# A change to a kernel

A Trainium2 kernel in Tile for eight cores. Each change is traced through the code before it is run; then its result is given, and at the end why.

## The inputs

From the reference program:

~~~python
kernel_name = 'mk_vit_tower_cls_d1_tok_img1024_r4_862aa5'
~~~

The reference program's inputs, by name, type and shape, before any split over the cores:

~~~text
x: bfloat16 [64, 3, 224, 224]
cls_tok: bfloat16 [1, 1, 256]
L0_tok_W_embed: bfloat16 [768, 256]
L0_tok_b_embed: bfloat16 [256]
L0_tok_pos_embed: bfloat16 [1, 196, 256]
L0_attn_W_qkv: bfloat16 [768, 256]
L0_attn_b_qkv: bfloat16 [768]
L0_attn_W_proj: bfloat16 [256, 256]
L0_attn_b_proj: bfloat16 [256]
L0_attn_proj_mat: bfloat16 [64, 16]
L0_ffn_gate_w: bfloat16 [256, 32]
L0_ffn_gate_b: bfloat16 [32]
L0_ffn_w1: bfloat16 [32, 256, 1024]
L0_ffn_b1: bfloat16 [32, 1024]
L0_ffn_w2: bfloat16 [32, 1024, 256]
L0_ffn_b2: bfloat16 [32, 256]
~~~

## The kernel

This version passes the check below. Parts that the changes do not touch are left out, as marked.

~~~python
from contextlib import ExitStack
import numpy as np
import ml_dtypes
import concourse.bass as bass
import concourse.tile as tile
from concourse import mybir
from concourse.replica_groups import get_cc_xor_peer_info
BF = mybir.dt.bfloat16
F32 = mybir.dt.float32
F16 = mybir.dt.float16
U32 = mybir.dt.uint32
ALU = mybir.AluOpType
ACT = mybir.ActivationFunctionType
AX = mybir.AxisListType
NT = 13
TOK = 1576
RPC = 128 * NT
EARLY = 6
CAP = 946
BIG = 100000.0
IMG = 197
ALL8 = ("core_a", "core_b", "hbm")
def input_shard_spec():
    return {
        "x": (ALL8, None, None, None),
        "L0_ffn_w1": (ALL8, None, None),
        "L0_ffn_b1": (ALL8, None),
        "L0_ffn_w2": (ALL8, None, None),
        "L0_ffn_b2": (ALL8, None),
    }
def _pairs():
    res = []
    for i in range(NT):
        n = min(128, TOK - i * 128)
        for b in range(8):
            lo = max(0, b * IMG - i * 128)
            hi = min(n, (b + 1) * IMG - i * 128)
            if hi > lo:
                res.append((i, b, lo, hi))
    return res
def _pack(nc, pool, name, parts, dt, eng):
    arr = np.ascontiguousarray(np.concatenate([p.reshape(128, -1) for p in parts.values()], axis=1))
    d = nc.inline_tensor(arr, name=name + "_c")
    t = pool.tile(list(arr.shape), dt, name=name)
# ... lines 45 to 55 left out
    def __init__(self, banks):
        self.free = {}
        self.busy = {}
        self.banks = {k: [(0.0, b) for b in v] for k, v in banks.items()}
        self.jobs = []
        self.end = 0.0
        self.seq = 0
    def spawn(self, gen, prio, ready=None):
        job = [self.end + 0.2 if ready is None else ready, prio, self.seq, gen, None]
        self.seq += 1
        job[4] = next(gen)
        self.jobs.append(job)
    def alloc(self, kind):
        lst = self.banks[kind]
        k = min(range(len(lst)), key=lambda z: lst[z][0])
        return lst.pop(k)[1]
    def release(self, kind, bank):
        self.banks[kind].append((self.end + 0.15, bank))
    def run(self):
        while self.jobs:
            best = None
            for job in self.jobs:
                eng, cost, kind, cond = job[4]
                if cond is not None and not cond():
                    continue
                start = max(self.free.get(eng, 0.0), job[0])
                if kind is not None:
                    if not self.banks[kind]:
                        continue
                    start = max(start, min(t for t, _ in self.banks[kind]))
                key = (round(start / 0.15), job[1], job[2])
                if best is None or key < best[0]:
                    best = (key, start, job)
            _, start, job = best
            eng, cost = job[4][0], job[4][1]
            self.end = start + cost
            self.free[eng] = self.end
            self.busy[eng] = self.busy.get(eng, 0.0) + cost
            end = self.end
            try:
                job[4] = next(job[3])
                job[0] = end + (0.13 if job[4][0] == eng else 0.2)
            except StopIteration:
                self.jobs.remove(job)
def kernel(tc, ins, outs):
# ... lines 101 to 105 left out
    xg = nc.dram_tensor("xg", [8, RPC, 256], BF)
    rret = nc.dram_tensor("rret", [32 * 1024, 256], BF)
    addd = nc.dram_tensor("addd", [2, IMG, 256], BF)
# ... lines 109 to 128 left out
    def row(v):
        return np.tile(np.asarray(v, np.float32), (128, 1))
    with (
        tc.sbuf_pool(name="const", bufs=1) as cp,
        tc.sbuf_pool(name="big", bufs=1) as bigp,
    ):
        es = ExitStack()
# ... lines 136 to 139 left out
        banks = [psb.tile([128, 512], F32, name=f"bank{j}") for j in range(8)]
        for t in banks:
            nc.vector.memset(t[:], 0.0)
        order = _Order({"m": banks[0:7]})
        kvb = banks[7][:, 0:272].rearrange("p (a b) -> p a b", b=34)
        xs = bigp.tile([97, TOK, 16], BF, name="xs", offset=0)
        we = ep.tile([97, 8, 256], BF, name="we")
        addt = ep.tile([128, NT, 256], BF, name="addt")
        xsi = xs[:, :, :].rearrange("p (b t) x -> p b (t x)", b=8)
        wev = ins["L0_tok_W_embed"].rearrange("(q s m) e -> s q m e", s=2, m=8)
        def load_image(b, parts=(0, 1), engs=None):
            for s in parts:
                for c in range(3):
                    p0 = s * 48 + c * 16
                    src = ins["x"][b, c].rearrange("(h y) w -> y h w", y=16)[:, :, 8 * s : 224]
                    dst = xsi[p0 : p0 + 16, b, 16:].rearrange("p (h w) -> p h w", w=224)[:, :, 0 : 224 - 8 * s]
                    (engs or nc.sync).dma_start(out=dst, in_=src)
        af = addd[:, :, :].rearrange("b t e -> (b t) e")
        def load_add(i):
            n = min(128, TOK - i * 128)
            o = (i * 128) % IMG
            nc.sync.dma_start(out=addt[:n, i, :], in_=af[o : o + n])
# ... lines 162 to 170 left out
        wqn = ep.tile([128, 6, 256], BF, name="wqn")
# ... lines 172 to 176 left out
        pmn = cp.tile([64, 16], BF, name="pmn")
        nc.gpsimd.dma_start(out=pmn[:], in_=ins["L0_attn_proj_mat"][:, :])
        bn = cp.tile([38, 128], BF, name="bn")
        nc.gpsimd.dma_start(out=bn[0:32], in_=ins["L0_ffn_b1"].rearrange("e (f p) -> (e f) p", p=128))
        nc.gpsimd.dma_start(out=bn[32:38], in_=ins["L0_attn_b_qkv"].rearrange("(o p) -> o p", p=128))
        cf = _pack(nc, cp, "cff", {
            "pm4": pm4m, "half": np.stack([np.arange(128) < 64, np.arange(128) >= 64], axis=1).astype(np.float32),
            "vmask": vm, "iota32": row(np.arange(32)), "tokid": tokid_n, "srcoff": row(np.arange(8) * RPC),
            "thr": row(np.tile(np.arange(3) * 128.0 + 640.5, 4)),
            "below": row([1.0 if c < me else 0.0 for me in range(8) for c in range(8)])}, F32, nc.gpsimd)
        bvb = cp.tile([128, 256], BF, name="bvb")
# ... lines 188 to 190 left out
        bpb = cp.tile([128, 256], BF, name="bpb")
        nc.gpsimd.dma_start(out=bpb[:], in_=ins["L0_attn_b_proj"].rearrange("(o e) -> o e", o=1).broadcast_to([128, 256]))
        wpn = ep.tile([128, 2, 256], BF, name="wpn")
        nc.gpsimd.dma_start(out=wpn[:], in_=ins["L0_attn_W_proj"].rearrange("(o p) d -> p o d", p=128))
        gbb = cp.tile([128, 32], BF, name="gbb")
        nc.gpsimd.dma_start(out=gbb[:], in_=ins["L0_ffn_gate_b"].rearrange("(o e) -> o e", o=1).broadcast_to([128, 32]))
        gw = cp.tile([128, 2, 32], BF, name="gw")
# ... lines 198 to 209 left out
        mask = cp.tile([128, 8], F32, name="mask")
        nc.vector.tensor_copy(mask[:], below[:, bass.ds(pid_v * 8, 8)])
        onesm = cp.tile([128, 128], BF, name="onesm")
        nc.vector.memset(onesm[:], 1.0)
        eps4 = cp.tile([128, 1], F32, name="eps4")
        nc.vector.memset(eps4[:], 1e-4)
        eps6 = cp.tile([128, 1], F32, name="eps6")
        nc.vector.memset(eps6[:], 1e-6)
        mhalf = cp.tile([128, 1], F32, name="mhalf")
        nc.vector.memset(mhalf[:], -0.5)
        one1 = cp.tile([128, 1], F32, name="one1")
        nc.vector.memset(one1[:], 1.0)
        warm = cp.tile([128, 1], F32, name="warm")
        nc.scalar.activation(warm[:], eps4[:], ACT.Exp)
        wqT = ep.tile([128, 2, 768], BF, name="wqT")
        wpT = cp.tile([128, 2, 256], BF, name="wpT")
        bT = cp.tile([128, 38], F32, name="bT")
        p4 = cp.tile([128, 2, 256], BF, name="p4")
        pmr = ep.tile([64, 8, 16], BF, name="pmr")
        esel2 = ep.tile([128, 2, 4, 256], BF, name="esel2")
# ... lines 230 to 271 left out
        h2 = cp.tile([128, NT, 256], F32, name="h2")
        h = h2
        qpT = ep.tile([128, 8, RPC], BF, name="qpT")
        attnT = ep.tile([128, 2, RPC], BF, name="attnT")
        xn2 = cp.tile([128, NT, 256], BF, name="xn2")
        mpk = [ep.tile([128, 128], BF, name=f"mpk{i}") for i in range(6)]
        for t in mpk:
            nc.gpsimd.memset(t[:], 0.0)
        kvs = [ep.tile([128, 8, 34], BF, name=f"kvs{i}") for i in range(2)]
        for t in kvs:
            nc.gpsimd.memset(t[:], 0.0)
        vaug = ep.tile([128, len(pairs), 16, 17], BF, name="vaug")
        nc.gpsimd.tensor_copy(vaug[:, :, :, 16], vmask.rearrange("p (k o) -> p k o", o=1).broadcast_to([128, len(pairs), 16]))
        nc.gpsimd.memset(xn2[:, 12, :], 0.0)
        oh = cp.tile([128, 2, NT, 32], BF, name="oh")
        ohs = cp.tile([128, NT, 32], BF, name="ohs")
        mxv = cp.tile([128, NT, 8], F32, name="mxv")
        mxi = cp.tile([128, NT, 8], U32, name="mxi")
        ei = cp.tile([128, NT, 2], F32, name="ei")
# ... lines 291 to 294 left out
        w1s = bigp.tile([128, 4, 2, 1024], BF, name="w1s", offset=0)
        w2s = bigp.tile([128, 4, 8, 256], BF, name="w2s", offset=16384)
        b2b = bigp.tile([128, 4, 256], BF, name="b2b", offset=32768)
        flags = {}
        state = {"done": 0, "ns": 0, "hold": 0}
        def bf_bank(bank):
            return bank[:, :].bitcast(BF)
        def token_gen(i):
# ... lines 303 to 313 left out
            st = wp.tile([128, 6], F32, name="bsta", bufs=6)
            mv = wp.tile([128, 2], F32, name="bmva", bufs=6)
            rs = wp.tile([128, 2], F32, name="brsa", bufs=6)
# ... lines 317 to 325 left out
            xn = wp.tile([128, 256], BF, name="xn", bufs=6)
# ... lines 327 to 334 left out
            xT = wp.tile([128, 2, 128], BF, name="xT", bufs=6)
# ... lines 336 to 345 left out
            qkT = wp.tile([128, 4, 128], BF, name="qkT", bufs=6)
# ... lines 347 to 350 left out
            mx = wp.tile([128, 2, 2, 8], F32, name="mx", bufs=6)
            mp = mpk[i % 6]
            F = {}
            cnt_ = {"red": 0}
            def reduce_gen(kq, r):
                f = F[kq, r]
                yield ("DVE", 0.6, None, None)
                nc.vector.tensor_reduce(mx[:n, r, kq, :], f[:n].rearrange("p (h f) -> p h f", f=64), AX.X, ALU.max)
                cnt_["red"] += 1
                if kq == 0:
                    order.release("m", f)
# ... lines 362 to 382 left out
            mT = wp.tile([128, 128], BF, name="mT", bufs=6)
# ... lines 384 to 386 left out
            kp = wp.tile([128, 8, 128], BF, name="kp", bufs=6)
            parts = {"n": 0}
            def kexp_gen(r, f):
                yield ("ACT", 0.57, None, None)
                nc.scalar.activation(kp[:n, r * 4 : r * 4 + 4, :].rearrange("p a b -> p (a b)"), f[:n], ACT.Exp, bias=eps4[:n])
                order.release("m", f)
                parts["n"] += 1
                if parts["n"] == 2:
                    state["hold"] -= 1
            def qexp_gen(r, f):
                yield ("ACT", 0.57, None, None)
                nc.scalar.activation(qpT[:, r * 4 : r * 4 + 4, t0 : t0 + n],
                                     f[:].rearrange("p (a t) -> p a t", t=128)[:, :, :n], ACT.Exp, bias=eps4[:])
                order.release("m", f)
                flags["q", i] = flags.get(("q", i), 0) + 1
# ... lines 402 to 441 left out
        def bias_gen(i, n):
            yield ("POOL", 0.62, None, None)
            nc.gpsimd.tensor_tensor(h[:n, i, :], h[:n, i, :], bpb[:n], ALU.add)
            flags["h", i] = True
# ... lines 446 to 459 left out
        def image_gen(b, sub, i):
# ... lines 461 to 472 left out
            den = wp.tile([128, 16], F32, name="den", bufs=4)
# ... lines 474 to 477 left out
            a_ = wp.tile([128, 16, 16], BF, name="attn", bufs=3)
# ... lines 479 to 494 left out
        def proj_gen(i):
# ... lines 496 to 504 left out
            st = wp.tile([128, 6], F32, name="bstb", bufs=4)
            mv = wp.tile([128, 2], F32, name="bmvb", bufs=4)
            rs = wp.tile([128, 1], F32, name="brsb", bufs=4)
# ... lines 508 to 514 left out
            xf = wp.tile([128, 256], F32, name="xf", bufs=3)
# ... lines 516 to 521 left out
            xl = wp.tile([128, 256], BF, name="xl", bufs=3)
# ... lines 523 to 532 left out
            if i in sends:
                a, b = sends[i]
                incs.append(cc.remote_dma_broadcast_einops(xgv[:, :, a:b, :], xn2[:, a:b, :], remote_sem=sem[state["ns"]],
                                                           repeat="R p t f -> S R p t f", exact_deps=True))
                state["ns"] += 1
# ... lines 538 to 543 left out
            xt = wp.tile([128, 4, 128], BF, name="xt2", bufs=3)
# ... lines 545 to 551 left out
            lg = wp.tile([128, 32], F32, name="lg", bufs=3)
# ... lines 553 to 569 left out
        acc = cp.tile([128, NT + 1, 32], BF, name="acc")
        nc.gpsimd.memset(acc[:, 0, :], 0.0)
        neg = cp.tile([128, 128], BF, name="neg")
        nc.gpsimd.memset(neg[:], -1.0)
        state["acc"] = 0
        cntall = cp.tile([128, 8, 64], F32, name="cntall")
        maprx = cp.tile([128, 2, 8, 32], F32, name="maprx")
        with tc.collective(replica_groups=[list(range(8))], shared_outs=[xg[:], cntall[:], maprx[:]], sems=7) as cc:
            sem = cc.sems
            xgv = xg[:].rearrange("r (p t) f -> r p t f", p=128)
            sends = {3: (0, 4), 7: (4, 8), 9: (8, 10), 11: (10, 12)}
            incs = []
            with tc.manual_schedule(engines={mybir.EngineType.PE, mybir.EngineType.Activation, mybir.EngineType.DVE, mybir.EngineType.Pool}):
                for i in range(NT):
                    order.spawn(token_gen(i), i, 2.2 * i)
# ... lines 585 to 597 left out
            with tc.manual_schedule(engines={mybir.EngineType.PE, mybir.EngineType.Activation, mybir.EngineType.DVE, mybir.EngineType.Pool}):
# ... lines 599 to 601 left out
                cnt = rp.tile([128, 64], F32, name="cnt")
                nc.vector.tensor_copy(cnt[:], cps[:, 0:64])
                inc = cc.remote_dma_broadcast_einops(cntall[:], cnt[:], remote_sem=sem[5], repeat="R p e -> S p R e")
                cc.wait_inc(sem[5], inc, acquire=[cntall[:]])
                incs.append(cc.remote_dma_broadcast_einops(xgv[:, :, 12:13, :], xn2[:, 12:13, :], remote_sem=sem[4],
                                                           repeat="R p t f -> S R p t f", exact_deps=True))
                for z, inc in enumerate(incs):
                    cc.wait_inc(sem[z], inc, acquire=[xg[:]])
                cnt1 = rp.tile([128, 32], F32, name="cnt1")
                nc.vector.tensor_scalar(cnt1[:], cnt[:, 0:32], -1.0, None, ALU.add)
                ei4 = rp.tile([128, 2, NT], F32, name="ei4")
                nc.vector.tensor_scalar(ei4[:], ei[:].rearrange("p i k -> p k i"), 4.0, None, ALU.mult)
                wk = rp.tile([128, NT, 2], F32, name="wk")
                dl = rp.tile([128, NT], F32, name="dl")
                nc.vector.tensor_tensor(dl[:], mxv[:, :, 1], mxv[:, :, 0], ALU.subtract)
                ex = rp.tile([128, NT], F32, name="ex")
# ... lines 618 to 620 left out
                tmp = rp.tile([128, 2, NT, 32], F32, name="tmp")
                pkl = rp.tile([128, 2, NT], F32, name="pkl")
                pk = rp.tile([128, 2, NT], F32, name="pk")
                nc.vector.tensor_tensor(tmp[:], pps[:, 0 : NT * 32].rearrange("p (o i e) -> p o i e", o=1, e=32).broadcast_to([128, 2, NT, 32]), oh[:], ALU.mult)
                nc.vector.tensor_reduce(pkl[:], tmp[:], AX.X, ALU.add)
                pks = rp.tile([128, 2, NT], F32, name="pks")
                nc.vector.tensor_copy(pks[:, :, 0:EARLY], pkl[:, :, 0:EARLY])
                nc.vector.tensor_scalar(pks[:, :, EARLY:NT], pkl[:, :, EARLY:NT], -1.0, None, ALU.mult)
                t1 = rp.tile([128, 4, 64], F32, name="t1")
                t2 = rp.tile([128, 2, 64], F32, name="t2")
                t3 = rp.tile([128, 2, 32], F32, name="t3")
                tot = rp.tile([128, 32], F32, name="tot")
                top = rp.tile([128, 32], F32, name="top")
# ... lines 634 to 640 left out
                base = rp.tile([128, 2, 32], F32, name="base")
                tb = rp.tile([128, 32], F32, name="tb")
                ww = rp.tile([128, 2, 32], F32, name="ww")
# ... lines 644 to 653 left out
                slot = rp.tile([128, 2, NT], F32, name="slot")
                pos = rp.tile([128, 2, NT], F32, name="pos")
                drop = rp.tile([128, 2, NT], F32, name="drop")
                hi_ = rp.tile([128, 2, NT], F32, name="hi_")
                lo_ = rp.tile([128, 2, NT], F32, name="lo_")
                eh = rp.tile([128, 2, NT], F32, name="eh")
# ... lines 660 to 670 left out
                nlo = rp.tile([128, 2, NT], F32, name="nlo")
# ... lines 672 to 674 left out
                for z in range(2 * NT):
                    k, i = z // NT, z % NT
                    A = mp.tile([128, 128], F16, name="A", bufs=26)
                    (nc.gpsimd if z % 3 == 1 else nc.vector).tensor_scalar(A[:], iotaa, eh[:, k, i : i + 1], tokid[:, i : i + 1], ALU.is_equal, ALU.mult)
                    B = mp.tile([128, 256], F16, name="B", bufs=26)
                    if z % 13 in (2, 5, 8, 11):
                        D = mp.tile([128, 256], F16, name="D", bufs=10)
# ... lines 682 to 689 left out
                mapl = rp.tile([128, 32, 4, 2], F32, name="mapl")
                nc.vector.tensor_copy(mapl[:, :, :, 0], mps[:, 0:128].rearrange("p (e j) -> p e j", j=4))
                nc.scalar.copy(mapl[:, :, :, 1], mps2[:, 0:128].rearrange("p (e j) -> p e j", j=4))
                inc = cc.remote_dma_broadcast_einops(maprx[:, 0], mapl[:].rearrange("p (s e) j h -> p s (e j h)", s=8), remote_sem=sem[6],
                                                     rearrange="R p S f -> S p R f")
                cc.wait_inc(sem[6], inc, acquire=[maprx[:, 0]])
        es4.close()
        mw = es3.enter_context(tc.sbuf_pool(name="moew", bufs=2))
        fin = rp.tile([128, 7, NT, 256], BF, name="fin")
        with tc.collective(replica_groups=[list(range(8))], shared_outs=[rret[:], fin[:]], sems=15) as cc:
            sem = cc.sems
            nc.vector.scalar_tensor_tensor(maprx[:, 1], maprx[:, 0], 0.5, srcoff.rearrange("p (c o) -> p c o", o=1).broadcast_to([128, 8, 32]),
                                           ALU.is_gt, ALU.mult)
            gs = rp.tile([128, 32], F32, name="gs")
            nc.vector.tensor_reduce(gs[:], maprx[:].rearrange("p z c f -> p f (z c)"), AX.X, ALU.add)
            gidx = rp.tile([128, 32], U32, name="gidx")
# ... lines 706 to 709 left out
            kept = rp.tile([128, 4], F32, name="kept")
            wid = rp.tile([128, 4, 5], U32, name="wid")
            wf = rp.tile([128, 4, 5], F32, name="wf")
            nc.vector.tensor_copy(kept[:], tot[:, bass.ds(pid_v * 4, 4)])
            nc.vector.tensor_scalar(wf[:, :, 0], kept[:], -320.0, 16.0, ALU.add, ALU.max)
            nc.vector.tensor_scalar(wf[:, :, 0], wf[:, :, 0], 320.0, None, ALU.min)
            nc.vector.tensor_scalar(wf[:, :, 1], kept[:], -640.0, 16.0, ALU.add, ALU.max)
            nc.vector.tensor_tensor(wf[:, :, 2:5], kept[:].rearrange("p (e o) -> p e o", o=1).broadcast_to([128, 4, 3]),
                                    thr.rearrange("p (e a) -> p e a", a=3), ALU.is_gt)
            nc.vector.tensor_scalar(wf[:, :, 2:5], wf[:, :, 2:5], 240.0, 16.0, ALU.mult, ALU.add)
            nc.vector.tensor_copy(wid[:], wf[:])
            jf = rp.tile([128, 2, NT], F32, name="jf")
            rk = rp.tile([128, 2, NT], F32, name="rk")
            late = rp.tile([128, 2, NT], F32, name="late")
            ridx = rp.tile([128, 2, NT], U32, name="ridx")
            ridl = rp.tile([128, 2, NT], U32, name="ridl")
            nlate = rp.tile([128, 1], F32, name="nlate")
            nlb = rp.tile([128, 1], BF, name="nlb")
            redo = rp.tile([128, 1], U32, name="redo")
            xgf = xg[:].rearrange("r t f -> (r t) f")
            order = _Order({"m": banks2})
            tiles = ((0, 5), (5, 8))
            def groups(p, e):
                if p == 0:
                    return [(0, 128, None), (128, 384, None), (384, 640, None)] if e == 0 else [(0, 320, None), (320, 640, 5 * e)]
                return [(0, 306, 5 * e + 1)]
            ready = {}
            def gather_gen(m):
                p, e, a = jobs[m]
                xe = mw.tile([128, 256], BF, name="xe", bufs=18)
                yield ("POOL", 0.97, None, lambda: m < 18 or ready.get(("x",) + jobs[m - 18]))
                nc.gpsimd.indirect_dma_start(
                    out=xe[:], out_offset=None, in_=xgf,
                    in_offset=bass.IndirectOffsetOnAxis(ap=gidx[:, e * 8 + a : e * 8 + a + 1], axis=0))
                if a == tiles[p][0]:
                    n = 640 - 256 * p
                    state2[p, e] = (mw.tile([128, 2, n], BF, name=f"xeT{p}", bufs=2), mw.tile([128, 8, n], BF, name=f"hT{p}", bufs=2))
                order.spawn(xt_gen(p, e, a, xe, state2[p, e][0]), 4 * p + e, order.end + 2.3)
                if a == tiles[p][0]:
                    for g in range(len(groups(p, e))):
                        order.spawn(w1_gen(p, e, g, *state2[p, e]), 4 * p + e + 0.1 * (g + 1))
                if m < 31:
                    order.spawn(gather_gen(m + 1), 4 * p + e, order.end)
            def xt_gen(p, e, a, xe, xeT):
                yield ("PE", 0.12, "m", lambda: e < 2 or ready.get(("w1", p, e - 2)))
                bk = order.alloc("m")
                tp = bf_bank(bk)
                for k in range(2):
                    nc.tensor.transpose(tp[:, k * 128 : k * 128 + 128], xe[:, k * 128 : k * 128 + 128], ident)
                yield ("DVE", 0.2, None, None)
                a0 = (a - tiles[p][0]) * 128
                nc.vector.tensor_copy(xeT[:, :, a0 : a0 + 128], tp[:, 0:256].rearrange("p (k t) -> p k t", k=2))
                order.release("m", bk)
                ready["x", p, e, a] = True
            def w1_gen(p, e, g, xeT, hT):
                c0, c1, reg = groups(p, e)[g]
                b0 = tiles[p][0]
                need = range(b0 + c0 // 128, b0 + (c1 + 127) // 128)
                dyn = (lambda ap: ap) if reg is None else (lambda ap: ap.shape_from_register(nc.tensor.shape_register(reg)))
                for f in range(8):
                    yield ("PE", 0.0009 * (c1 - c0), "m", lambda: all(ready.get(("x", p, e, a)) for a in need) and (e < 2 or ready.get(("w2", p, e - 2))) and (reg is None or ready.get(("r", e))))
                    hp = order.alloc("m")
                    for k in range(2):
                        nc.tensor.matmul(dyn(hp[:, 0 : c1 - c0]), lhsT=w1s[:, e, k, f * 128 : f * 128 + 128],
                                         rhs=dyn(xeT[:, k, c0:c1]), start=(k == 0), stop=(k == 1))
                    order.spawn(gelu_gen(p, e, g, f, hp, hT), 4 * p + e)
                if c1 == 640 or p:
                    ready["w1", p, e] = True
            def gelu_gen(p, e, g, f, hp, hT):
                c0, c1 = (0, 384) if p else groups(p, e)[g][0:2]
                yield ("ACT", 0.15 + 0.00083 * (c1 - c0), None, None)
                nc.scalar.activation(hT[:, f, c0:c1], hp[:, 0 : c1 - c0], ACT.Gelu, bias=bT[:, e * 8 + f : e * 8 + f + 1])
                order.release("m", hp)
                ready["h", p, e, g] = ready.get(("h", p, e, g), 0) + 1
                if ready["h", p, e, g] == 8:
                    ready["c", p, e] = 384 if p else c1
                if ready["h", p, e, g] == 8 and g == 0:
                    order.spawn(w2_gen(p, e, hT), 4 * p + e)
            def w2_gen(p, e, hT):
                ye = mw.tile([128, 5 - 2 * p, 256], BF, name=f"ye{p}", bufs=2)
                for a in range(*tiles[p]):
                    yield ("PE", 0.86, "m", lambda: ready.get(("c", p, e), 0) >= (a + 1 - tiles[p][0]) * 128)
                    yp = order.alloc("m")
                    dyn = (lambda ap: ap.shape_from_register(nc.tensor.shape_register(5 * e + a - 3))) if p else (lambda ap: ap)
                    a0 = (a - tiles[p][0]) * 128
                    for f in range(8):
                        nc.tensor.matmul(dyn(yp[:, 0:256]), lhsT=hT[:, f, a0 : a0 + 128],
                                         rhs=dyn(w2s[:, e, f, :]), start=(f == 0), stop=(f == 7))
                    order.spawn(out_gen(p, e, a, yp, ye), 4 * p + e)
                ready["w2", p, e] = True
            def width_gen(e):
                yield ("PE", 2.0, None, None)
                _, vals = nc.values_load_multi_w_load_instructions(wid[0:1, e, :], engines=(mybir.EngineType.PE,), min_val=16, max_val=512,
                    skip_runtime_bounds_check_because="the widths are clamped to 16..320 where they are computed")
                for j0, j1 in ((0, 4), (4, 5)):
                    nc.tensor.move_shape([nc.tensor.shape_register(5 * e + j) for j in range(j0, j1)],
                                         [[(1, vals[j]), (1, 1), (1, 1), (1, 1)] for j in range(j0, j1)])
                ready["r", e] = True
            rinc = {}
            def out_gen(p, e, a, yp, ye):
                yield ("DVE", 0.34, None, None)
                nc.vector.tensor_tensor(ye[:, a - tiles[p][0], :], yp[:, 0:256], b2b[:, e, :], ALU.add)
                order.release("m", yp)
                ready["s", p, e] = ready.get(("s", p, e), 0) + 1
                if a in (1, 4, 6, 7):
                    order.spawn(back_gen(p, e, {1: 0, 4: 2, 6: 5, 7: 7}[a], a + 1, ye), -1)
            def back_gen(p, e, a0, a1, ye):
                yield ("POOL", 0.3, None, None)
                n = 640 - 256 * p
                r0 = p * 32 * 640 + 8 * e * n
                b0 = tiles[p][0]
                m = CAP - 896 if a0 == 7 else 128
                dst = rret[r0 : r0 + 8 * n].rearrange("(j a p) f -> j p a f", j=8, p=128)[:, :m, a0 - b0 : a1 - b0, :]
                rinc[p, e] = rinc.get((p, e), 0) + cc.remote_dma_broadcast_einops(
                    dst, ye[:m, a0 - b0 : a1 - b0, :], remote_sem=sem[4 * p + e], repeat="R p a f -> S R p a f", exact_deps=True)
                if p == 0 and e == 3 and a1 == 5:
                    for z in range(4):
                        cc.wait_inc(sem[z], rinc[0, z], acquire=[rret[z * 8 * 640 : (z + 1) * 8 * 640, :]])
                if p == 1 and e == 1 and a1 == 8:
                    order.spawn(early_gen(0, 7), 20)
                if p == 1 and e == 3 and a1 == 8:
                    order.spawn(early_gen(7, 2 * EARLY), 20)
                    order.spawn(add_gen(), 21, order.end + 9.0)
            def early_gen(lo, hi):
                for m in range(lo, hi):
                    i, k = m // 2, m % 2
                    yield ("POOL", 0.97, None, lambda: ready.get("zero") == 2 and ready.get("ridx"))
                    nc.gpsimd.indirect_dma_start(
                        out=ys[:, k, i, :], out_offset=None, in_=rret[0 : 32 * 640, :],
                        in_offset=bass.IndirectOffsetOnAxis(ap=ridx[:, k, i : i + 1], axis=0), bounds_check=32 * 640 - 1, oob_is_err=False)
            def add_gen():
                for i in range(EARLY):
                    yield ("DVE", 0.9, None, lambda: ready.get(("s", 1, 3)) == 3)
                    add(i)
            def add(i):
                n = min(128, TOK - i * 128)
                for k in range(2):
                    nc.vector.scalar_tensor_tensor(h2[:n, i, :] if k == 0 else ys[:n, 1, i, :], ys[:n, k, i, :], wk[:n, i, k : k + 1],
                                                   h2[:n, i, :], ALU.mult, ALU.add)
            def late_gen():
                yield ("DVE", 0.2, None, None)
                nc.vector.tensor_scalar(jf[:], ei4[:], 0.0625, -0.375, ALU.mult, ALU.add)
                yield ("DVE", 0.2, None, None)
                nc.vector.tensor_scalar(jf[:], jf[:], 12582912.0, -12582912.0, ALU.add, ALU.add)
                yield ("DVE", 0.2, None, None)
                nc.vector.tensor_scalar(jf[:], jf[:], -31.0, None, ALU.mult)
                yield ("DVE", 0.2, None, None)
                nc.vector.scalar_tensor_tensor(jf[:], ei4[:], 2.0, jf[:], ALU.mult, ALU.add)
                yield ("DVE", 0.2, None, None)
                nc.vector.scalar_tensor_tensor(rk[:], jf[:], 640.0, slot[:], ALU.mult, ALU.add)
                yield ("DVE", 0.2, None, None)
                nc.vector.tensor_scalar(late[:], slot[:], 639.5, None, ALU.is_gt)
                yield ("DVE", 0.2, None, None)
                nc.vector.tensor_scalar(jf[:], jf[:], -256.0, 32.0 * 640.0 - 640.0, ALU.mult, ALU.add)
                yield ("DVE", 0.2, None, None)
                nc.vector.tensor_tensor(jf[:], jf[:], late[:], ALU.mult)
                yield ("DVE", 0.2, None, None)
                nc.vector.tensor_tensor(rk[:], rk[:], jf[:], ALU.add)
                yield ("DVE", 0.2, None, None)
                nc.vector.tensor_scalar(jf[:], drop[:], BIG / 1024.0, None, ALU.mult)
                yield ("DVE", 0.2, None, None)
                nc.vector.tensor_tensor(rk[:], rk[:], jf[:], ALU.max)
                yield ("DVE", 0.2, None, None)
                nc.vector.tensor_copy(ridx[:], rk[:])
                yield ("DVE", 0.2, None, None)
                nc.vector.tensor_scalar(jf[:], late[:], -BIG, BIG, ALU.mult, ALU.add)
                yield ("DVE", 0.2, None, None)
                nc.vector.tensor_tensor(rk[:], rk[:], jf[:], ALU.add)
                yield ("DVE", 0.2, None, None)
                nc.vector.tensor_copy(ridl[:], rk[:])
                ready["ridx"] = True
                yield ("DVE", 0.2, None, None)
                nc.vector.scalar_tensor_tensor(jf[:], drop[:], -1.0, late[:], ALU.mult, ALU.add)
                yield ("DVE", 0.2, None, None)
                nc.vector.tensor_scalar(jf[:], jf[:], 0.0, None, ALU.max)
                yield ("DVE", 0.2, None, None)
                nc.vector.tensor_reduce(nlate[:], jf[:, :, 0:EARLY], AX.XY, ALU.add)
                yield ("DVE", 0.2, None, None)
                nc.vector.tensor_copy(nlb[:], nlate[:])
                yield ("PE", 0.1, "m", None)
                bk = order.alloc("m")
                nc.tensor.matmul(bk[:, 0:1], lhsT=onesm[:], rhs=nlb[:], start=True, stop=True)
                yield ("DVE", 0.2, None, None)
                nc.vector.tensor_copy(redo[:], bk[:, 0:1])
                order.release("m", bk)
            ys = bigp.tile([128, 2, NT, 256], BF, name="ys", offset=34816)
            def zero_gen():
                for k in range(2):
                    yield ("DVE", 1.8, None, None)
                    nc.vector.memset(ys[:, k], 0.0)
                    ready["zero"] = ready.get("zero", 0) + 1
            state2 = {}
            jobs = [(p, e, a) for p in range(2) for e in range(4) for a in range(*tiles[p])]
            with tc.manual_schedule(engines={mybir.EngineType.PE, mybir.EngineType.Activation, mybir.EngineType.DVE, mybir.EngineType.Pool}):
                order.spawn(gather_gen(0), 0, 0.0)
                for e in range(4):
                    order.spawn(width_gen(e), 0, (0.0, 2.0, 20.0, 26.0)[e])
                order.spawn(zero_gen(), 19, 20.0)
                order.spawn(late_gen(), 0, 9.0)
                order.run()
            print("ORDER2", order.free, order.busy)
            for e in range(4):
                r0 = 32 * 640 + e * 8 * 384
                cc.wait_inc(sem[4 + e], rinc[1, e], acquire=[rret[r0 : r0 + 8 * 384, :]])
            rrf = rret[:]
            of = out.rearrange("b t e -> (b t) e")
            SP = mybir.EngineType.SP
            def fetch(i, k, late_only=False):
                n = min(128, TOK - i * 128)
                nc.gpsimd.indirect_dma_start(
                    out=ys[:n, k, i, :], out_offset=None, in_=rrf,
                    in_offset=bass.IndirectOffsetOnAxis(ap=(ridl if late_only else ridx)[:n, k, i : i + 1], axis=0), bounds_check=32 * 1024 - 1, oob_is_err=False)
            with tc.manual_schedule(engines={mybir.EngineType.Pool, mybir.EngineType.DVE}):
                again = nc.values_load(redo[0:1, 0:1], engines=(mybir.EngineType.Pool, mybir.EngineType.DVE), min_val=0, max_val=128 * 2 * EARLY)
                with tc.If(again > 0):
                    for i in range(EARLY):
                        nc.vector.memset(ys[:, :, i, :], 0.0)
                        fetch(i, 0, late_only=True)
                        fetch(i, 1)
                        add(i)
                for what, a, b, z in (("send", 0, 2, 0), ("fetch", 6, 8, 0), ("send", 2, 6, 1), ("fetch", 8, 10, 0), ("add", 6, 8, 0), ("send", 6, 8, 2),
                                      ("fetch", 10, 12, 0), ("add", 8, 10, 0), ("send", 8, 10, 3), ("fetch", 12, 13, 0), ("add", 10, 12, 0),
                                      ("send", 10, 12, 4), ("add", 12, 13, 0), ("send", 12, 13, 5)):
                    if what == "fetch":
                        for i in range(a, b):
                            fetch(i, 0)
                            fetch(i, 1)
                    elif what == "add":
                        for i in range(a, b):
                            add(i)
                    else:
                        for arm in tc.SwitchCoreId([mybir.EngineType.Pool, SP], n=128):
                            r = arm.logical % 8
                            if r:
                                peer = get_cc_xor_peer_info(arm.logical, r)
                                cc.remote_dma(fin[:, r - 1, a:b, :], ys[:, 1, a:b, :], remote_sem=sem[8 + z],
                                              pid=peer.peer_pid, routing_id=peer.peer_routing_id, dma_engine_mask=peer.peer_dma_mask)
                                continue
                            total = 0
                            for q in range(1, 8):
                                total += bin(get_cc_xor_peer_info(arm.logical + q, q).peer_dma_mask).count("1")
                            cc.wait_inc(sem[8 + z], total, acquire=[fin[:, :, a:b, :]])
                            for t in range(a, b):
                                m = min(128, TOK - t * 128)
                                nc.sync.dma_start(out=of[t * 128 : t * 128 + m], in_=ys[:m, 1, t, :])
                                nc.sync.dma_start(out=of.rearrange("(c t) f -> t c f", c=8)[t * 128 : t * 128 + m, 1:8, :],
                                                  in_=fin[:m, :, t, :])
        es3.close()
        es2.close()
~~~

## The check

Each version is built for the chip and then run in the instruction-level simulator with its race detector on. The run must end, and the outputs must be finite and agree with the reference within bounds. A version can fail by a data race, a semaphore race, a deadlock, NaN or inf, wrong values, a read of memory that it has not written, or a refusal by the build. The simulator fills memory that was never written with NaN and refuses most reads of bytes that still belong to an earlier tile. Tile gives a tile its slot at its first write; tiles of one tag take their slots in the order in which the code first writes them, while other ready work may be reordered; a deadlock over slots is found when the kernel is built. The race detector takes semaphore waits and drains, with what follows from them, as order. Queue order serves between TensorE's matmuls and transposes, except in the row-tile case below; on another engine it does not order a compute instruction's write after an earlier compute instruction's read, whatever the distance. It also counts as data races, when nothing orders them, two engines on one PSUM bank and 32-partition quadrant, reads included; two matmuls from different row tiles of one tiling mode into one bank and quadrant; and two Pool instructions in which different Q7 cores both read or both write the same 16 partitions, the cores being counted from each operand's start partition. A wait on an engine's compute instruction covers its earlier compute instructions. Most reads of SBUF or PSUM bytes last written under another tensor's name are refused, padding included.

## Change 1, to the kernel above

~~~diff
--- before.py
+++ after.py
@@ -908,9 +908,6 @@
                 order.spawn(late_gen(), 0, 9.0)
                 order.run()
             print("ORDER2", order.free, order.busy)
-            for e in range(4):
-                r0 = 32 * 640 + e * 8 * 384
-                cc.wait_inc(sem[4 + e], rinc[1, e], acquire=[rret[r0 : r0 + 8 * 384, :]])
             rrf = rret[:]
             of = out.rearrange("b t e -> (b t) e")
             SP = mybir.EngineType.SP
@@ -922,12 +919,15 @@
             with tc.manual_schedule(engines={mybir.EngineType.Pool, mybir.EngineType.DVE}):
                 again = nc.values_load(redo[0:1, 0:1], engines=(mybir.EngineType.Pool, mybir.EngineType.DVE), min_val=0, max_val=128 * 2 * EARLY)
                 with tc.If(again > 0):
+                    for e in range(4):
+                        r0 = 32 * 640 + e * 8 * 384
+                        cc.wait_inc(sem[4 + e], rinc[1, e], acquire=[rret[r0 : r0 + 8 * 384, :]])
                     for i in range(EARLY):
                         nc.vector.memset(ys[:, :, i, :], 0.0)
                         fetch(i, 0, late_only=True)
                         fetch(i, 1)
                         add(i)
-                for what, a, b, z in (("send", 0, 2, 0), ("fetch", 6, 8, 0), ("send", 2, 6, 1), ("fetch", 8, 10, 0), ("add", 6, 8, 0), ("send", 6, 8, 2),
+                for what, a, b, z in (("send", 0, 3, 0), ("send", 3, 6, 1), ("fetch", 6, 8, 0), ("fetch", 8, 10, 0), ("add", 6, 8, 0), ("send", 6, 8, 2),
                                       ("fetch", 10, 12, 0), ("add", 8, 10, 0), ("send", 8, 10, 3), ("fetch", 12, 13, 0), ("add", 10, 12, 0),
                                       ("send", 10, 12, 4), ("add", 12, 13, 0), ("send", 12, 13, 5)):
                     if what == "fetch":
~~~

### Trace

1. Hunk 1 deletes the loop of four `cc.wait_inc(sem[4 + e], rinc[1, e], ...)` calls that followed `order.run()`. It concerns semaphores 4..7 and `rret` rows 20480..32767.
Hunk 2a puts the same loop inside `with tc.If(again > 0):`, before the redo work.
Hunk 2b alters the step list: the sends become (0,3) on z=0 and (3,6) on z=1, both ahead of the (6,8) fetch. It touches `ys`, `fin`, `sem[8]` and `sem[9]`.

2. Send ranges. Before: 0..2, 2..6, 6..8, 8..10, 10..12, 12..13. After: 0..3, 3..6, then the same four. The union is still 0..13 with no overlap, so `fin[:, r - 1, a:b, :]` and the output rows are each written once. z still takes 0..5 once each, and sem[8..13] lies within `sems=15`.

3. Does the wait total change with three tiles instead of two? `total` is a sum of bits of `peer_dma_mask` over q = 1..7 and has no term in a or b. One `remote_dma` per peer and per z remains, so the count is consistent.

4. Are tiles 0..5 complete when sent earlier? `add_gen` runs `add(0)`..`add(5)` inside `order.run()`, and `add` with k=1 writes `ys[:n, 1, i, :]`. Both sends follow this and the If, on tracked tiles. Tile 5 is covered by `range(EARLY)`. The earlier send needs no `fetch` result: those write `ys` at i = 6 and above.

5. What did the deleted waits do? In `back_gen`, p=1 gives n=384 and r0 = 20480 + 3072·e. Every peer's `remote_dma_broadcast_einops(..., remote_sem=sem[4 * p + e])` lands in those rows. For p=0 the wait is printed inside `back_gen` (`if p == 0 and e == 3 and a1 == 5`) and covers z = 0..3, rows 0..20479 only. For p=1 the removed loop was the only printed acquire of rows 20480..32767.

6. Who reads those rows? `early_gen` uses `rret[0 : 32 * 640, :]` with `bounds_check=32 * 640 - 1`, so it stays below 20480. `fetch` uses `in_=rrf`, all 32768 rows, with `bounds_check=32 * 1024 - 1`. It runs in the If for i = 0..5, and unconditionally in the step list for i = 6..12.

7. Which arm runs? `redo` is the matmul with `onesm` of `nlate`, the number of undropped choices in tiles 0..5 with `slot > 639.5`. Eight cores hold 768 early tokens each with two choices: 12288 choices over 32 experts, 384 on average. Slots over 639 need an expert with more than 640 early choices, provided early tokens are ranked first, as the split of `pks` at `EARLY` indicates; the slot lines are left out in part. `again == 0` is therefore the expected case, and the branch with the four waits is skipped.

8. With the branch skipped, take the first trip `("fetch", 6, 8, 0)`: `fetch(6, 0)` gathers from `rrf` with `ridx[:n, 0, 6:7]`. Late choices have rank in `slot` of 640 and above, and `late_gen` maps those to rows past 20480. Middle trip i = 9 and last trip i = 12 do the same. Each reads rows that peers write by remote DMA counted in sem[4..7].

9. Could some other wait supply the order? The `wait_inc` on `sem[8 + z]` counts peers' `fin` writes. A peer issues those after its p=1 broadcasts, but the Trainium skill states that DMAs are not ordered with one another by engine or queue; only the full completion increment shows that data landed. The p=0 semaphores are counted by different DMAs. `add_gen` waits for the local `("s", 1, 3)`, which is host-side scheduling of local work. Nothing closes the gap.

10. Is the taken arm sound? There the waits precede the fetches, so only that arm is ordered. Its legality in an If is not shown to be a problem by the printed lines.

11. Secondary effects on the skipped arm: sem[4..7] receive increments that no wait consumes before the collective ends, and unarrived rows could be read as NaN or unwritten. Both hang on timing or on unseen builder behaviour.

12. Ranking: the unordered pair, peers' remote write of `rret` rows 20480 and up against the gather in `fetch(6..12)`, exists on every schedule with `again == 0`, however late the writes land. A data race on `rret` is the forecast; unwritten reads come behind it.

Verdict before the run: it fails with a data race (chance of passing: 6 in 100).

### Result

The version failed with a data race.

~~~text
concourse.bass_interp.WorkerRaceCondition: Worker process crashed during simulation: 1 (exit code 1), 2 (exit code 1), 3 (exit code 1), 4 (exit code 1), 6 (exit code 1), 7 (exit code 1)
Worker 1 raised bass_rust.RaceCondition: Multi-core race on rret: prior op issued by core 7, current op issued by core 0 (detected on core 0)
READ(rret) without proper synchronization with prior op WRITE(rret) that updates collective_12_88 to 28, but this READ only waited on collective_12_88 >= 0. The current op is SDMA packet #58 on SWDGE queue 0 (qPoolDynamic) engine 0.
Prior Instruction I-3470 :  PL RemoteDMABroadcastHostgenTriggerAnt wait:S[DVE_88]>=478 out=[dt.bfloat16@rret_set+6094848:[[98304, 8], [1, 12800]]] in=[dt.bfloat16@ye1_3419_set+512:[[768, 50], [1, 256]]] contiguous_bytes=512 remote_sem=113 remote_sem_name=collective_12_88 local_sem_update=SyncUpdate(sync_type='semaphore', id=116, ant_name='DMAHOSTGEN0_88', update_mode='sem-add-imm', update_value=16, update_reg=None) src_stride_d=0 src_stride_i=262144 src_stride_j=0 dst_stride_s=196608 dst_stride_i=512 dst_stride_j=0 dim_i=50 dim_j=1 dst_shared=False cce=0 cce_dtype=0 replica_group_size=8 port_p [cut]
Current Instruction I-4145 :  PL DMACopy wait:S[DMASW2_88]>=144 out=[dt.bfloat16@ys_2610_set+1536:[[6656, 128], [1, 256]]] in=[dt.bfloat16@rret_set:[[256, 32768], [1, 256]], dt.uint32@ridx_2605_set+6:[[26, 128], [1, 1]], R[Pool_val_32767_4143]] queue=qPoolDynamic mode=Copy oob_is_err=False cce_op=AluOpType.bypass single_packet=False ant_dge_precooked=False  update:S[DMASW2_88]+=16 layer=timed_kernel
Prior Instruction Traceback:
File "kernel.py", line 909, in kernel
order.run()
File "kernel.py", line 96, in run
job[4] = next(job[3])
File "kernel.py", line 823, in back_gen
rinc[p, e] 
~~~

## Why change 1 failed

Another version passed the same check. Against the failing version:

~~~diff
--- before.py
+++ after.py
@@ -918,15 +918,19 @@
                     in_offset=bass.IndirectOffsetOnAxis(ap=(ridl if late_only else ridx)[:n, k, i : i + 1], axis=0), bounds_check=32 * 1024 - 1, oob_is_err=False)
             with tc.manual_schedule(engines={mybir.EngineType.Pool, mybir.EngineType.DVE}):
                 again = nc.values_load(redo[0:1, 0:1], engines=(mybir.EngineType.Pool, mybir.EngineType.DVE), min_val=0, max_val=128 * 2 * EARLY)
-                with tc.If(again > 0):
+                def last_arrivals():
                     for e in range(4):
                         r0 = 32 * 640 + e * 8 * 384
                         cc.wait_inc(sem[4 + e], rinc[1, e], acquire=[rret[r0 : r0 + 8 * 384, :]])
+                with tc.If(again > 0) as branch:
+                    last_arrivals()
                     for i in range(EARLY):
                         nc.vector.memset(ys[:, :, i, :], 0.0)
                         fetch(i, 0, late_only=True)
                         fetch(i, 1)
                         add(i)
+                with branch.Else():
+                    last_arrivals()
                 for what, a, b, z in (("send", 0, 3, 0), ("send", 3, 6, 1), ("fetch", 6, 8, 0), ("fetch", 8, 10, 0), ("add", 6, 8, 0), ("send", 6, 8, 2),
                                       ("fetch", 10, 12, 0), ("add", 8, 10, 0), ("send", 8, 10, 3), ("fetch", 12, 13, 0), ("add", 10, 12, 0),
                                       ("send", 10, 12, 4), ("add", 12, 13, 0), ("send", 12, 13, 5)):
~~~

The rule that decides the case is that a `cc.wait_inc` executes nothing by default; it makes this core's later accesses to the acquired buffer wait, so the read's own path must carry it. Change 1 left the four declarations for `rret` rows 20480..32767 only inside `with tc.If(again > 0):`, which has no Else.

The current access writes `ys` at +1536 = 6·256 through `ridx` at +6. That is `fetch(6, 0)`, the first gather after the join. Its source is all 32768 rows.

The prior write lands at 6094848/256 = row 23808 = 20480 + 3072 + 256. That is `back_gen` with p=1, e=1, a0=7 (50 rows), counted on `sem[5]`. Two broadcasts of 16 give 32; this write raises it to 28, and the read waited for 0. The skipped path announces nothing itself: the join only pads its count up to the taken arm's total, so the gather's wait there is met without any peer's increment.

The original loop stood before the If. The repair declares the same counts in both arms through `last_arrivals()`, so the later gathers wait for the peers' increments on every path. This cures the fault.

On a chip this is harm as well: a late slot maps to 384·j + slot + 19840, at least row 20480, and the DMA page says data has landed only at the full increment. An early gather can take stale rows.

The trace in hindsight. Steps 5 to 9 decided it: lost acquire, skipped branch, `fetch(6, 0)` over all of `rrf`. The message confirms the read after the join and its pair, and its wait for 0 fits the skipped arm.

Step 4 is false in "those write `ys` at i = 6 and above": `fetch(i, 0, late_only=True)` and `fetch(i, 1)` in the If write i = 0..5. The sends still follow them.

Step 11's "increments that no wait consumes before the collective ends" stands: the skipped arm announces none of them, and the padded count needs no peer's increment.

Step 7's 768 early tokens a core, 12288 choices and 384 average recount correctly; its ranking of early tokens first leaned on left-out slot lines. The taken arm of the failing version was not run as far as the message shows.

To carry over. When a `cc.wait_inc` moves into a conditional arm, list every later access to the acquired buffer after the join, and, if there is one, check that the path skipping the arm declares the same counts.
